# A change to a kernel

A Trainium2 kernel in raw Bass. Each change is traced through the code before it is run; then its result is given, and at the end why.

## The inputs

From the reference program:

~~~python
kernel_name = 'mk_decoder_preln_d2_seqx_r8_99a5a8'
~~~

The reference program's inputs, by name, type and shape:

~~~text
x: float32 [4, 256, 256]
ctx_2048: float32 [4, 256, 256]
itok_BxS_13_99985: int32 [4, 256]
L0_attn_Wqkv: float32 [256, 768]
L0_attn_Wo: float32 [256, 256]
L0_ffn_Wg: float32 [16, 256]
L0_ffn_W1: float32 [16, 176, 256]
L0_ffn_W3: float32 [16, 176, 256]
L0_ffn_W2: float32 [16, 256, 176]
L0_ffn_Ws1: float32 [352, 256]
L0_ffn_Ws3: float32 [352, 256]
L0_ffn_Ws2: float32 [256, 352]
L1_attn_w_qkv: float32 [768, 256]
L1_attn_w_proj: float32 [256, 256]
L1_ffn_w_gate: float32 [1024, 256]
L1_ffn_w_up: float32 [1024, 256]
L1_ffn_w_down: float32 [256, 1024]
L1_ffn_ln_weight: float32 [1024]
~~~

## The kernel

This version passes the check below. Parts that the changes do not touch are left out, as marked.

~~~python
from contextlib import ExitStack
import numpy as np
import concourse.bass as bass
from concourse import mybir
ALU = mybir.AluOpType
ACT = mybir.ActivationFunctionType
AX = mybir.AxisListType
F32 = mybir.dt.float32
F16 = mybir.dt.float16
BF16 = mybir.dt.bfloat16
I32 = mybir.dt.int32
U32 = mybir.dt.uint32
RADD = bass.bass_isa.ReduceOp.add
RMAX = bass.bass_isa.ReduceOp.max
P = 128
B, S, D = 4, 256, 256
T = B * S
KT = D // P
JT = S // P
H, HD = 16, 16
G4 = H // 4
QKV = 3 * D
# ... lines 23 to 26 left out
MOE_PAD = MOE_TILES * P
E1, F1 = 4, 256
HASH_TILES = E1 * F1 // P
VOCAB = 12500
# ... lines 31 to 34 left out
FP8_LEAST = 2.0 ** -6
FP8_ROUND = 1.5 * 2.0 ** 20
MASKED = -1e30
W_COLS = KT * MOE_PAD
W_SLICE = W_COLS // B
TERN = 2048
C_ID, C_QK, C_KQ, C_COS, C_SIN, C_SELH, C_PAD = 0, P, 2 * P, 3 * P, 3 * P + 32, 3 * P + 64, 3 * P + 80
C_COLS = C_PAD + 12
def constants():
# ... lines 44 to 46 left out
    c[:, C_QK:C_QK + P] = np.where(r[None, :] > r[:, None], MASKED, 0.0)
    c[:, C_KQ:C_KQ + P] = np.where(r[:, None] > r[None, :], MASKED, 0.0)
# ... lines 49 to 54 left out
    for row in (0, 16, 64, 80):
        c[row:row + 16, C_SELH:C_SELH + 16] = np.eye(16)
    c[:, C_PAD:C_PAD + 12] = -np.arange(2, 14, dtype=np.float32)
    return c
def selections():
# ... lines 60 to 64 left out
    sel1 = np.zeros((E1, E1 * F1), np.float16)
    for e in range(E1):
# ... lines 67 to 70 left out
        self.sem, self.per = sem, per
    def at(self, turn, k):
        return turn * self.per + k
def decoder(nc, x, tok, w0, wg, ctxT, w1, w3, w2, tern, lnw, const, ident16, sel0, sel1, out):
    ctx = ExitStack()
    with ctx:
        cursor = [-(-nc.sbuf_base // 32) * 32]
        def sb(name, shape, dt, at=None):
            size = int(np.prod(shape[1:])) * {F32: 4, F16: 2, BF16: 2, I32: 4}[dt]
            if at is None:
                at = cursor[0]
                cursor[0] += -(-size // 32) * 32
            t = nc.alloc_sbuf_tensor_at(name, shape, dt, offset=at)
            assert at + size <= nc.sbuf_usable_end, (name, at + size)
            return t
        def sig(name, per=1):
            return Signal(ctx.enter_context(nc.semaphore(name)), per)
        xs = sb("xs", [P, 2 * B, D], F32)
        cst = sb("cst", [P, C_COLS], F32)
        id16 = sb("id16", [P, P], F16)
        idb = sb("idb", [P, P], BF16)
        mask_qk = sb("mask_qk", [P, 4, P], BF16)
        mask_kq = sb("mask_kq", [P, 4, P], BF16)
        selh = sb("selh", [P, H, P], BF16)
        half = sb("half", [P, 11], F32)
        wt_at = cursor[0]
        w0h = sb("w0h", [P, 2080], F16)
        w0l = sb("w0l", [P, 2080], F16)
        c8 = sb("c8", [P, B, KT, D], F16)
# ... lines 100 to 102 left out
        csw = sb("csw", [P, B, KT, 2], F32)
        ch = sb("ch", [P, B, KT, D], F16)
        cl = sb("cl", [P, B, KT, D], F16)
        wh = [sb(f"w{n}h", [P, W_COLS], F16) for n in (1, 3, 2)]
        wl = [sb(f"w{n}l", [P, W_COLS], F16) for n in (1, 3, 2)]
# ... lines 108 to 114 stand in the diff
        yal = sb("yal", [P, KT, T], F16)
        qk_at = cursor[0]
        qTs, kTs = zip(*[(sb(f"qT{n}", [P, H // 2, S], F16), sb(f"kT{n}", [P, H // 2, S], F16)) for n in range(2)])
        sel0s = sb("sel0s", [33, MOE_PAD], F16, at=qk_at)
        p_at = cursor[0]
# ... lines 120 to 122 left out
        qst = sb("qst", [P, JT, H, 64], F16)
        kst = sb("kst", [P, JT, H, 64], F16)
        vts = [sb(f"vt{n}", [P, JT, H, 32], F32) for n in range(2)]
# ... lines 126 to 131 left out
        yTh = sb("yTh", [P, KT, S], F16)
        yTl = sb("yTl", [P, KT, S], F16)
# ... lines 134 to 138 left out
        nmx = sb("nmx", [P, JT, H], F32)
# ... lines 140 to 149 left out
        cmb = sb("cmb", [P, JT, KT, 2], F32)
# ... lines 151 to 158 left out
        gm = sb("gm", [P, JT, 12], F32)
# ... lines 160 to 163 left out
        mk = sb("mk", [P, JT, 20], F32)
# ... lines 165 to 168 left out
        cT = sb("cT", [33, T], F16)
        tki = sb("tki", [P, 2 * B], I32)
        tkf = sb("tkf", [P, 2 * B], F32)
        tge = sb("tge", [P, 2 * B, E1 + 1], F32)
        toh = sb("toh", [P, 2 * B, E1], F16)
        cT1 = sb("cT1", [E1, T], F16)
# ... lines 175 to 179 left out
        cam = sb("cam", [P, 16], F32)
# ... lines 181 to 185 left out
        sil = sb("sil", [P, 2, 512], F32, at=p_at)
        hb = sb("hb", [P, 2, 512], F32, at=p_at + 4096)
        hc = sb("hc", [P, 2, 512], F32, at=p_at + 8192)
        hh = sb("hh", [P, 2, 512], F16, at=st_at)
        hl = sb("hl", [P, 2, 512], F16, at=st_at + 2048)
# ... lines 191 to 199 stand in the diff
        fw = sb("fw", [P, 2, INNER], F32, at=w_at + 20480)
        fq = sb("fq", [P, 2, INNER], F16, at=w_at + 28672)
        fqT = sb("fqT", [P, 2, 8, P], F16, at=w_at + 32768)
        fsq = sb("fsq", [P, 2, INNER], BF16, at=w_at + 36864)
        ssq = sb("ssq", [P, 2], F32, at=w_at + 45056)
        sse = sb("sse", [P, 2], F32, at=w_at + 45088)
        rms = sb("rms", [P, 2], F32, at=w_at + 45120)
        ga = sb("ga", [P, 2], F32, at=w_at + 45152)
        gb = sb("gb", [P, 2], F32, at=w_at + 45184)
        gc = sb("gc", [P, 2], F32, at=w_at + 45216)
        gd = sb("gd", [P, 2], F32, at=w_at + 45248)
        ge = sb("ge", [P, 2], F32, at=w_at + 45280)
        gf = sb("gf", [P, 2], F32, at=w_at + 45312)
        gg = sb("gg", [P, 2, 2, JT], F32, at=w_at + 45344)
        ff = sb("ff", [P, 2, INNER], F32, at=w_at + 47424)
        fyT = sb("fyT", [P, 2, KT, S], F16, at=w_at + 45376)
        ps = ctx.enter_context(nc.psum_tensor("ps", [P, 8, 512], F32))
# ... lines 217 to 224 stand in the diff
        d_wst = sig("d_wst", 48)
        d_abs = [sig("d_abs0", 16), sig("d_abs1", 16)]
        d_sel0 = sig("d_sel0")
        d_ts = [sig("d_ts0", 16), sig("d_ts1", 16)]
        d_lnw = sig("d_lnw")
        d_out = sig("d_out", 16)
        k_pool = sig("k_pool")
        k_dve = sig("k_dve")
        w0_hi = sig("w0_hi")
        w0_lo = sig("w0_lo")
        c_amax = sig("c_amax")
        c_all = sig("c_all")
        c_done = sig("c_done")
        c_hi = sig("c_hi")
        c_lo = sig("c_lo")
        t_ok = sig("t_ok")
        t_T = sig("t_T")
# ... lines 242 to 281 left out
        cw_ok = sig("cw_ok")
# ... lines 283 to 309 left out
        x_v = x.rearrange("b (j p) d -> p b j d", p=P)
        out_v = out.rearrange("b (j p) d -> p b j d", p=P)
        xb = xs[:, :, :].rearrange("p (b j) d -> p b j d", b=B)
# ... lines 313 to 320 left out
            return 3 * B + (2 * b + 2 if b < B - 1 else 2 * B - 1)
        def q_head(b):
            return B + (2 * b - 1 if b else 0)
        def q_output(b):
# ... lines 325 to 341 stand in the diff
            load_slices(0)
            with sp.Fori(1, B) as b:
                sp.wait_ge(wst_lo.sem, b * 3)
                load_slices(b)
            sp.wait_ge(av_ok.sem, av_ok.at(B - 2, 4))
            sp.dma_start(sel0s[:, :], sel0).then_inc(d_sel0.sem, 16)
            sp.wait_ge(wst_lo.sem, 3 * B)
            for n in range(4):
                if n >= 2:
                    sp.wait_ge(abs_ok.sem, n - 1)
                sp.dma_start(tstage[:, n % 2, :], tern[:, n * TERN:(n + 1) * TERN]).then_inc(d_abs[n % 2].sem, 16)
            for n in range(4):
                sp.wait_ge(abs_ok.sem, n + 3 if n < 2 else 4)
                if n >= 2:
                    sp.wait_ge(tern_q.sem, n - 1)
                sp.dma_start(tstage[:, n % 2, :], tern[:, n * TERN:(n + 1) * TERN]).then_inc(d_ts[n % 2].sem, 16)
            sp.wait_ge(x_ok.sem, 2 * B + 2)
            sp.dma_start(lnwb[:, :], lnw[None, :].to_broadcast([P, INNER])).then_inc(d_lnw.sem, 16)
            with sp.Fori(0, B) as b:
                sp.wait_ge(f_add.sem, 2 * b + 2)
                sp.dma_start(out_v[:, bass.ds(b, 1)], xb[:, bass.ds(b, 1)]).then_inc(d_out.sem, 16)
            sp.wait_ge(d_out.sem, 16 * B)
        @block.gpsimd
        def _(g):
            def rsqrt_ln(ln):
                g.wait_ge(moments.sem, ln + 1)
                g.tensor_tensor(ve[:, :], mv[:, :, 1], half[:, 8:10], ALU.add).then_inc(veps.sem, 1)
                g.wait_ge(veps.sem, ln + 1)
                g.tensor_tensor(rstd[:, :], ve[:, :], half[:, 0:2], ALU.pow).then_inc(rstd_ok.sem, 1)
            def split_lo(b, n):
                g.wait_ge(wst_hi.sem, wst_hi.at(b, n + 1))
                g.tensor_tensor(wl[n][:, bass.ds(b * W_SLICE, W_SLICE)], stage[:, n, :],
                                wh[n][:, bass.ds(b * W_SLICE, W_SLICE)], ALU.subtract).then_inc(wst_lo.sem, 1)
# ... lines 375 to 384 left out
            g.memset(ctk[:, :, :], 1.0).then_inc(k_pool.sem, 1)
            g.wait_ge(k_pool.sem, 1)
            for vt in vts:
                g.memset(vt[:, :, :, HD:HD + 1], 1.0).then_inc(k_pool.sem, 1)
            rsqrt_ln(head(0))
            g.wait_ge(c_amax.sem, 1)
            g.partition_all_reduce(cam2[:, :], cam[:, :], P, RMAX).then_inc(c_all.sem, 1)
            g.wait_ge(d_ctx.sem, 16)
            g.tensor_scalar(ch[:, :, :, :], cs[:, :, :, :], 1.0, None, ALU.mult).then_inc(c_hi.sem, 1)
            g.wait_ge(c_hi.sem, 1)
            g.tensor_tensor(cl[:, :, :, :], cs[:, :, :, :], ch[:, :, :, :], ALU.subtract).then_inc(c_lo.sem, 1)
# ... lines 396 to 408 left out
            g.wait_ge(cw_ok.sem, B + 1)
            g.partition_all_reduce(aall[:, :], asum[:, :], P, RADD).then_inc(p_step.sem, 1)
            g.wait_ge(p_step.sem, 1)
            g.tensor_tensor(wsc[:, 2:5], aall[:, 2:8:2], aall[:, 3:8:2], ALU.add).then_inc(p_step.sem, 1)
# ... lines 413 to 415 left out
            g.tensor_scalar(wms[:, 1:2], aall[:, 1:2], 1.0 / (D * D), 1e-5, ALU.mult, ALU.max).then_inc(p_step.sem, 1)
# ... lines 417 to 420 left out
            for n in range(4):
# ... lines 422 to 424 left out
                for a, z, k in parts:
                    g.tensor_scalar(w[:, a:z], w[:, a:z], winv[:, k:k + 1], ROUND, ALU.mult, ALU.add).then_inc(p_step.sem, 1)
# ... lines 427 to 431 left out
                g.tensor_scalar(wt[:, n, :], w, -ROUND, None, ALU.add).then_inc(tern_q.sem, 1)
# ... lines 433 to 439 left out
            for t in range(2 * B):
# ... lines 441 to 445 left out
                for c in range(2):
                    g.wait_ge(f_h.sem, f_h.at(t, c + 1))
                    g.tensor_tensor(fw[:, j, c * 512:(c + 1) * 512], fh[:, j, c * 512:(c + 1) * 512],
                                    lnwb[:, c * 512:(c + 1) * 512], ALU.mult).then_inc(f_w.sem, 1)
                g.wait_ge(f_sq.sem, t + 1)
                g.tensor_tensor(sse[:, j:j + 1], ssq[:, j:j + 1], half[:, 10:11], ALU.add).then_inc(p_step.sem, 1)
# ... lines 452 to 454 left out
        def _(pe):
# ... lines 456 to 479 left out
            def stack(it, u):
# ... lines 481 to 487 left out
                src = (qst, kst)[u % 2]
# ... lines 489 to 566 left out
            def first_turn(it):
                if it < B:
                    turn32(y, y_ok.sem, head(it) + 1)
                else:
                    turn16(q_head(it - B))
            def project(it, j):
                if j == 0:
                    pe.wait_ge(f_lo.sem if it < B else q_ev.sem, (head(it) if it < B else q_head(it - B)) + 1)
                else:
                    pe.wait_ge(rope_ok.sem, rope_ok.at(it, 1))
                    pe.wait_ge(v_ok.sem, v_ok.at(it, 1))
                lh = lambda kt: yTh[:, kt, j * P:(j + 1) * P]
                ll = lambda kt: yTl[:, kt, j * P:(j + 1) * P]
                for bank, a, z in ((6, 0, 512), (7, 512, QKV)):
                    if it < B:
                        mm = three(ps[:, bank, 0:z - a], lh, ll, lambda kt: W(w0h, kt, a, z), lambda kt: W(w0l, kt, a, z))
                    else:
                        for kt in range(KT):
                            mm = pe.matmul(ps[:, bank, 0:z - a], lh(kt), wt[:, 0, kt * QKV + a:kt * QKV + z],
                                           start=(kt == 0), stop=(kt == 1))
                mm.then_inc(qkv_ok.sem, 1)
            def router_turned(b):
# ... lines 589 to 591 left out
                for j in range(JT):
                    mm = pe.transpose(bank16(6)[:, j * P:(j + 1) * P], ctk[:, j, :], id16[:, :])
# ... lines 594 to 596 left out
            def logits(b):
                pe.wait_ge(f_lo.sem, router(b) + 1)
                for j in range(JT):
                    t = b * S + j * P
                    mm = three(ps[:, 1, j * E0:(j + 1) * E0], lambda kt: yah[:, kt, t:t + P], lambda kt: yal[:, kt, t:t + P],
                               lambda kt: WG(w0h, kt), lambda kt: WG(w0l, kt))
                mm.then_inc(lg_ok.sem, 1)
            def phase_a(it, more, router_of=None):
                scores_exp(it, 0)
                scores_exp(it, 1)
                if more:
                    first_turn(it + 1)
# ... lines 609 to 611 left out
                if more:
                    project(it + 1, 0)
# ... lines 614 to 621 left out
                if more:
                    project(it + 1, 1)
# ... lines 624 to 640 left out
            def phase_b0(b, more):
                turn32(o, o_ok.sem, o_ok.at(b, 4))
                if b:
                    router_turned(b - 1)
                next_scores(b, more, (0, 1, 2))
# ... lines 646 to 651 stand in the diff
                mm.then_inc(att_ok.sem, 1)
                next_scores(b, more, (3,))
                turn16(b)
                next_scores(b, more, (4, 5))
                if b == 0:
                    pe.wait_ge(c_done.sem, 1)
                pe.wait_ge(q_ev.sem, b + 1)
                for j in range(JT):
                    for kt in range(KT):
                        mm = pe.matmul(ps[:, 6 + j, kt * D:(kt + 1) * D], yTh[:, kt, j * P:(j + 1) * P],
                                       c8[:, b, kt, :], start=True, stop=True)
# ... lines 663 to 665 left out
            def phase_b1(b, more):
# ... lines 667 to 672 left out
                for j in range(JT):
                    for kt in range(KT):
# ... lines 675 to 681 left out
            def experts(half_, tiles, first, gate, up, down, sel, weights):
                t0 = half_ * 512
                def inner(p, par, read):
                    if read is not None:
                        pe.wait_ge(e_hc.sem, read)
                    for w, bank, ready in ((gate, 2, e_a), (up, 4, e_b)):
                        if w is None:
                            continue
                        for m, (a, c) in enumerate(((0, 0), (0, 1), (1, 0))):
                            for kt in range(KT):
                                mm = pe.matmul(ps[:, bank + par, :], w(a, kt, p, par), (yah, yal)[c][:, kt, t0:t0 + 512],
                                               start=(m == 0 and kt == 0), stop=(m == 2 and kt == KT - 1))
# ... lines 694 to 710 left out
                        inner(p, par, 2 * p + (first + par - 1))
                        outer(p - 1, par, 2 * p + (first + par - 1), False)
                last = tiles // 2
                if tiles % 2:
                    inner(last, 0, first + tiles - 2)
# ... lines 716 to 737 stand in the diff
            for b in range(B):
                phase_a(b, b < B - 1, b - 1 if b else None)
                phase_b0(b, b < B - 1)
            router_norm_turned(B - 1)
            logits(B - 1)
            router_turned(B - 1)
            pe.wait_ge(wst_lo.sem, 3 * B)
            pe.wait_ge(cw_ok.sem, B + 1)
# ... lines 746 to 755 left out
            first_turn(B)
            for j in range(JT):
                project(B, j)
# ... lines 759 to 768 left out
            for half_ in range(2):
                if half_:
                    pe.wait_ge(x_ok.sem, 3 * B + 3)
                experts(half_, HASH_TILES, 2 * MOE_TILES + half_ * HASH_TILES,
                        lambda a, kt, p, par: cflat[a][:, bass.ds(p * 512 + (kt * D + par * P), P)], None,
                        lambda a, p, par: cflat[a][:, bass.ds(p * 512 + par * D, D)],
                        lambda p, par: sel1s[:, bass.ds(p * 256 + par * P, P)], cT1)
            def gate_up(t):
                b, j = divmod(t, 2)
                pe.wait_ge(q_ev.sem, 3 * B + b + 1)
                for c in range(2):
# ... lines 780 to 782 left out
                    for w in range(2):
                        for kt in range(KT):
# ... lines 785 to 788 left out
            def rounded_turned(b):
                pe.wait_ge(q_ok.sem, 3 * B + b + 1)
                for kt in range(KT):
                    for j in range(JT):
                        mm = pe.transpose(bank16(6)[:, kt * S + j * P:kt * S + (j + 1) * P],
                                          qq[:, j, kt * P:(kt + 1) * P], id16[:, :])
                mm.then_inc(q_T.sem, 1)
            def down(t):
                b, j = divmod(t, 2)
                pe.wait_ge(f_q.sem, t + 1)
                for c in range(8):
                    mm = pe.transpose(bank16(6)[:, c * P:(c + 1) * P], fq[:, j, c * P:(c + 1) * P], id16[:, :])
# ... lines 801 to 813 left out
                if t < 2 * B - 1:
                    gate_up(t + 1)
                if t:
                    down(t - 1)
# ... lines 818 to 828 stand in the diff
            def quantised(turn):
                act.wait_ge(q_T.sem, turn + 1)
                act.activation(yTh[:, :, :], bank16(7)[:, 0:KT * S].rearrange("p (k t) -> p k t", k=KT),
                               ACT.Copy).then_inc(q_ev.sem, 1)
            def stacks(it, j):
                act.wait_ge(rope_ok.sem, rope_ok.at(it, j + 1))
                q = rr[:, j, 0:D].rearrange("p (h c) -> p h c", h=H)
                k = rr[:, j, D:2 * D].rearrange("p (h c) -> p h c", h=H)
                for slot in range(2):
                    act.activation(qst[:, j, :, slot * HD:(slot + 1) * HD], q, ACT.Copy)
                    last = act.activation(kst[:, j, :, 2 * slot * HD:(2 * slot + 1) * HD], k, ACT.Copy)
                last.then_inc(qk_hi.sem, 1)
                act.activation(vts[it % 2][:, j, :, 0:HD], ps[:, 7, 0:D].rearrange("p (h c) -> p h c", h=H), ACT.Copy,
                               scale=1.0 if it < B else scal[:, j:j + 1]).then_inc(v_ok.sem, 1)
            def turned_queries(it, u):
                act.wait_ge(st_T.sem, st_T.at(it, 2 * u + 1))
                act.activation(qTs[it % 2][:, 4 * u:4 * u + 4, :], bank16(6)[:, :].rearrange("p (a t) -> p a t", a=4),
                               ACT.Copy).then_inc(st_a.sem, 1)
            def maxima_high(it):
                act.wait_ge(mx_ok.sem, mx_ok.at(it, 12))
                for j in range(JT):
                    last = act.activation(mtok[:, j, :, 0:H], nmx[:, j, None, :].to_broadcast([P, 2, H]), ACT.Copy)
                last.then_inc(m_hi.sem, 1)
            def maxima_turned(it):
                act.wait_ge(m_T.sem, m_T.at(it, 1))
                act.activation(mT[:, :], bank16(0, BF16)[:, 0:S], ACT.Copy).then_inc(m_ok.sem, 1)
            def exponentials(it, n):
# ... lines 856 to 858 left out
                for par in range(2):
                    dst = pk1[n // 3][:, par, :] if n % 3 == 0 else pk0[:, n % 3 - 1, par, :]
                    act.activation(dst, ps[:, 2 + 2 * (n % 2) + par, :], ACT.Exp,
                                   scale=float(HD) ** -0.5).then_inc(p_ok.sem, 1)
            def first_turn(it):
                if it < B:
                    split_hi(head(it), yTh[:, :, :])
                else:
                    quantised(q_head(it - B))
# ... lines 868 to 872 left out
            def router_turned(b):
                act.wait_ge(cw_T.sem, b + 1)
                act.activation(cT[:, b * S:(b + 1) * S], bank16(6)[0:33, 0:S], ACT.Copy).then_inc(cw_ok.sem, 1)
            def slices(b, n):
                act.wait_ge(d_wst.sem, 48 * b + 48)
                act.activation(wh[n][:, b * W_SLICE:(b + 1) * W_SLICE], stage[:, n, :], ACT.Copy).then_inc(wst_hi.sem, 1)
            def phase_a(it, more, router_of=None):
                exponentials(it, 0)
                exponentials(it, 1)
                if more:
                    first_turn(it + 1)
# ... lines 884 to 889 left out
                if more:
                    stacks(it + 1, 0)
                exponentials(it, 4)
                if more:
                    stacks(it + 1, 1)
                exponentials(it, 5)
                if more:
# ... lines 897 to 905 stand in the diff
                maxima_turned(it)
            start(0)
            for b in range(B):
                more = b < B - 1
# ... lines 910 to 931 left out
            def tile(n, par, recycled):
# ... lines 933 to 937 left out
                act.activation(hh[:, par, :], hc[:, par, :], ACT.Copy).then_inc(e_hi.sem, 1)
            def experts(tiles, first, parts=()):
# ... lines 940 to 948 left out
                for part in parts[2:]:
                    magnitudes(part)
# ... lines 951 to 963 left out
            def rounded_turned(b):
                act.wait_ge(q_T.sem, 3 * B + b + 1)
                act.activation(fyT[:, b % 2, :, :], bank16(6)[:, 0:KT * S].rearrange("p (k t) -> p k t", k=KT),
                               ACT.Copy).then_inc(q_ev.sem, 1)
# ... lines 968 to 973 left out
            def squares(t):
                j = t % 2
                act.wait_ge(f_h.sem, f_h.at(t, 2))
                act.activation(fsq[:, j, :], fh[:, j, :], ACT.Square, scale=float(INNER) ** -0.5,
                               accum_out=ssq[:, j:j + 1]).then_inc(f_sq.sem, 1)
            def down(t):
                act.wait_ge(f_qT.sem, t + 1)
                act.activation(fqT[:, t % 2, :, :], bank16(6)[:, :].rearrange("p (c t) -> p c t", c=8),
                               ACT.Copy).then_inc(f_ev.sem, 1)
# ... lines 983 to 998 left out
        def _(dve):
            start, count = [0], [0]
            sites = [0]
            def alone():
                dve.tensor_copy(idle[:, sites[0]:sites[0] + 1], cst[:, 0:1])
                sites[0] += 1
            def link(ins):
                count[0] += 1
# ... lines 1007 to 1033 stand in the diff
                    last = dve.bn_stats(st[:, j, :], tile_of(b, j))
                last.then_inc(stats.sem, 1)
                dve.wait_ge(stats.sem, ln + 1)
                for j in range(JT):
                    last = dve.bn_aggr(mv[:, j, :], st[:, j, :])
                last.then_inc(moments.sem, 1)
            def normalised(ln, b, dst=y):
                dve.wait_ge(rstd_ok.sem, ln + 1)
                for j in range(JT):
                    last = TS(dst[:, j, :], tile_of(b, j), mv[:, j, 0:1], rstd[:, j:j + 1], ALU.subtract, ALU.mult)
                last.then_inc(y_ok.sem, 1)
                dve.wait_ge(y_ok.sem, ln + 1)
            def layer_norm(ln, b):
                moments_of(ln, b)
# ... lines 1048 to 1061 stand in the diff
            def int8(src, scales):
                link(dve.tensor_reduce(am[:, 0:2], src[:, :, :], AX.X, ALU.max, apply_absolute_value=True))
                link(TS(sf[:, 0:2], am[:, 0:2], 1e-5, None, ALU.max))
                TS(sd[:, 0:2], sf[:, 0:2], 1.0 / 127.0, None, ALU.mult)
                link(dve.reciprocal(ri[:, 0:2], sf[:, 0:2]))
                link(TS(sc[:, 0:2], ri[:, 0:2], 127.0, None, ALU.mult))
                for dst, w in scales:
                    TS(dst, sd[:, 0:2], wms[:, w:w + 1], None, ALU.mult)
                for j in range(JT):
                    last = TS(qf[:, j, :], src[:, j, :], sc[:, j:j + 1], ROUND, ALU.mult, ALU.add)
                link(last)
                TS(qq[:, :, :], qf[:, :, :], -ROUND, 127.0, ALU.add, ALU.min).then_inc(q_ok.sem, 1)
            def low_parts(it, j):
                dve.wait_ge(qk_hi.sem, qk_hi.at(it, j + 1))
                q = rr[:, j, 0:D].rearrange("p (h c) -> p h c", h=H)
                k = rr[:, j, D:2 * D].rearrange("p (h c) -> p h c", h=H)
                TT(qst[:, j, :, 2 * HD:3 * HD], q, qst[:, j, :, 0:HD], ALU.subtract)
                TT(kst[:, j, :, HD:2 * HD], k, kst[:, j, :, 0:HD], ALU.subtract).then_inc(qk_st.sem, 1)
            def turned_keys(it, u):
                dve.wait_ge(st_T.sem, st_T.at(it, 2 * u + 2))
                dve.tensor_copy(kTs[it % 2][:, 4 * u:4 * u + 4, :],
                                bank16(7)[:, :].rearrange("p (a t) -> p a t", a=4)).then_inc(st_d.sem, 1)
            def maximum(it, n):
# ... lines 1085 to 1087 left out
                for par in range(2):
                    dve.tensor_reduce(nmx[:, int(n % 3 > 0), first + par:first + 2 * heads:2],
                                      ps[:, 2 * (n % 3) + par, :].rearrange("p (h k) -> p h k", k=width),
                                      AX.X, ALU.max, negate=True).then_inc(mx_ok.sem, 1)
            def maxima_low(it):
                dve.wait_ge(m_hi.sem, m_hi.at(it, 1))
                for j in range(JT):
                    last = TT(mtok[:, j, :, H:2 * H], nmx[:, j, None, :].to_broadcast([P, 2, H]), mtok[:, j, :, 0:H], ALU.subtract)
# ... lines 1096 to 1099 left out
            def normal(it, grp):
# ... lines 1101 to 1103 left out
                for j in range(JT):
                    last = TT(o[:, j, 64 * grp:64 * grp + 64].rearrange("p (h c) -> p h c", h=4), heads[:, j, :, 0:HD],
                              rc[:, grp % 2, j, :, None].to_broadcast([P, 4, HD]), ALU.mult)
                last.then_inc(o_ok.sem, 1)
            def first_norm(it):
                layer_norm(head(it), it % B)
                if it >= B:
                    int8(y, [(scal[:, :], 0)])
# ... lines 1112 to 1114 left out
            def queries_keys(it, j):
                dve.wait_ge(qkv_ok.sem, qkv_ok.at(it, j + 1))
                if it < B:
                    qk = ps[:, 6, :].rearrange("p (h c) -> p h c", c=HD)
                    cosb = cst[:, None, C_COS + HD * j:C_COS + HD * (j + 1)].to_broadcast([P, 2 * H, HD])
                    TT(rA[:, :].rearrange("p (h c) -> p h c", c=HD), qk, cosb, ALU.mult)
                    pairs = lambda t: t.rearrange("p (h c two) -> p h c two", c=HD // 2, two=2)
                    for s_ in range(2):
                        sinb = cst[:, C_SIN + HD * j:C_SIN + HD * (j + 1)].rearrange("p (c two) -> p c two", two=2)[:, None, :, s_]
                        last = TT(pairs(rB[:, :])[:, :, :, s_], pairs(ps[:, 6, :])[:, :, :, 1 - s_],
                                  sinb.to_broadcast([P, 2 * H, HD // 2]), ALU.mult)
                    link(last)
                    TT(rr[:, j, :], rA[:, :], rB[:, :], ALU.add).then_inc(rope_ok.sem, 1)
                else:
                    TS(rr[:, j, :], ps[:, 6, :], scal[:, j:j + 1], None, ALU.mult).then_inc(rope_ok.sem, 1)
                dve.wait_ge(rope_ok.sem, rope_ok.at(it, j + 1))
            def router_norm(b):
                moments_of(router(b), b)
                normalised(router(b), b, yr)
            def router_low(b):
                split_lo(router(b), yal[:, :, b * S:(b + 1) * S], yah[:, :, b * S:(b + 1) * S], bank=0)
            def router_scores(b):
                dve.wait_ge(lg_ok.sem, b + 1)
                lg = ps[:, 1, 0:2 * E0].rearrange("p (j e) -> p j e", j=JT)
                link(dve.tensor_reduce(lnm[:, :], lg, AX.X, ALU.max, negate=True))
                TT(lgt[:, :, :], lg, lnm[:, :, None].to_broadcast([P, JT, E0]), ALU.add).then_inc(lg_d.sem, 1)
            def router_groups(b):
                dve.wait_ge(lg_ex.sem, b + 1)
                link(dve.tensor_reduce(lsm[:, :], lex[:, :, :], AX.X, ALU.add))
                link(dve.reciprocal(lrc[:, :], lsm[:, :]))
                link(TT(prob[:, :, :], lex[:, :, :], lrc[:, :, None].to_broadcast([P, JT, E0]), ALU.mult))
                link(dve.tensor_reduce(gm[:, :, 0:4], prob[:, :, :].rearrange("p j (g e) -> p (j g) e", g=4), AX.X, ALU.max))
                for j in range(JT):
                    last = dve.max(gt[:, j, :], gm[:, j, 0:8])
                link(last)
                link(dve.tensor_copy(gt[:, :, 2:8], gm[:, :, 4:10]))
                for j in range(JT):
                    last = dve.match_replace(gr[:, j, :], gt[:, j, :], gm[:, j, :], 0.0)
                link(last)
                link(TT(gs[:, :, :], gm[:, :, 0:4], gr[:, :, 0:4], ALU.is_gt))
                link(TS(gs1[:, :, :], gs[:, :, :], -1.0, None, ALU.add))
            def router_experts(b):
                for j in range(JT):
                    last = TT(cw[:, j, :].rearrange("p (g e) -> p g e", g=4), prob[:, j, :].rearrange("p (g e) -> p g e", g=4),
                              gs[:, j, :, None].to_broadcast([P, 4, 4]), ALU.mult)
                link(last)
                for j in range(JT):
                    last = TT(mk[:, j, 0:E0].rearrange("p (g e) -> p g e", g=4), cw[:, j, :].rearrange("p (g e) -> p g e", g=4),
                              gs1[:, j, :, None].to_broadcast([P, 4, 4]), ALU.add)
                link(last)
                for j in range(JT):
                    last = dve.max(tt[:, j, :], mk[:, j, 0:E0])
                link(last)
                link(dve.tensor_copy(tt[:, :, 4:8], mk[:, :, 16:20]))
                for j in range(JT):
                    last = dve.match_replace(mr[:, j, :], tt[:, j, :], mk[:, j, :], 0.0)
                link(last)
                link(TT(cw[:, :, :], mk[:, :, 0:E0], mr[:, :, 0:E0], ALU.subtract))
                link(dve.tensor_copy(ctk[:, :, 0:E0], cw[:, :, :]))
                TT(ctk[:, :, E0:2 * E0], cw[:, :, :], ctk[:, :, 0:E0], ALU.subtract).then_inc(ctk_ok.sem, 1)
            def phase_a(it, more, router_of=None):
# ... lines 1176 to 1181 stand in the diff
                    first_low(it + 1)
                if routes:
                    router_low(router_of)
                if more:
# ... lines 1186 to 1194 stand in the diff
                    queries_keys(it + 1, 1)
                    low_parts(it + 1, 0)
                normal(it, 1)
                if more:
# ... lines 1199 to 1204 stand in the diff
                if more:
# ... lines 1206 to 1211 stand in the diff
                for n in ns:
# ... lines 1213 to 1222 stand in the diff
                    turned_keys(it, u)
                for n in range(6):
# ... lines 1225 to 1236 stand in the diff
                dve.wait_ge(att_ok.sem, b + 1)
                TT(xj(b), xj(b), ps[:, 6, :].rearrange("p (j d) -> p j d", j=JT), ALU.add).then_inc(x_ok.sem, 1)
                dve.wait_ge(x_ok.sem, 2 * b + 1)
                moments_of(context(b), b)
                next_maxima(b, more, (2,))
                normalised(context(b), b)
                four = lambda t: t[:, :, :].rearrange("p j (k c) -> p (j k) c", k=KT)
                link(dve.tensor_reduce(am[:, 0:4], four(y), AX.X, ALU.max, apply_absolute_value=True))
                link(TS(sf[:, 0:4], am[:, 0:4], 1e-4, None, ALU.max))
                TS(sd[:, 0:4], sf[:, 0:4], 1.0 / FP8_MAX, None, ALU.mult)
                link(dve.reciprocal(ri[:, 0:4], sf[:, 0:4]))
                link(TS(sc[:, 0:4], ri[:, 0:4], FP8_MAX, None, ALU.mult))
                link(TT(four(qf), four(y), sc[:, 0:4, None].to_broadcast([P, 4, P]), ALU.mult))
                to_e4m3(qq[:, :, :].rearrange("p j d -> p (j d)"), qf[:, :, :].rearrange("p j d -> p (j d)"),
                        rA[:, :], rB[:, :]).then_inc(q_ok.sem, 1)
                next_maxima(b, more, (3, 4, 5))
                for j in range(JT):
                    last = TT(cmb[:, j, :, :], sd[:, 2 * j:2 * j + 2, None].to_broadcast([P, KT, 2]), csw[:, b, :, :], ALU.mult)
# ... lines 1255 to 1258 left out
                scaled = rr[:, :, :].rearrange("p j (k n c) -> p (j k n) c", k=KT, n=2)
                link(TT(scaled, ps[:, 6:8, :].rearrange("p j (k n c) -> p (j k n) c", k=KT, n=2),
                        cmb[:, :, :, :].rearrange("p j k n -> p (j k n)")[:, :, None].to_broadcast([P, 8, P]), ALU.mult))
                link(TT(xj(b), xj(b), rr[:, :, 0:D], ALU.add))
                TT(xj(b), xj(b), rr[:, :, D:2 * D], ALU.add).then_inc(x_ok.sem, 1)
# ... lines 1264 to 1272 left out
            def tile(n, par, up):
# ... lines 1274 to 1276 left out
                TT(hb[:, par, :], sil[:, par, :], ps[:, (4 if up else 2) + par, :], ALU.mult).then_inc(e_hb.sem, 1)
                dve.wait_ge(e_hb.sem, n + 1)
                dve.wait_ge(e_c.sem, n + 1)
                TT(hc[:, par, :], hb[:, par, :], ps[:, 6 + par, :], ALU.mult).then_inc(e_hc.sem, 1)
                dve.wait_ge(e_hi.sem, n + 1)
                TT(hl[:, par, :], hc[:, par, :], hh[:, par, :], ALU.subtract).then_inc(e_lo.sem, 1)
            def experts(tiles, first, up, half_):
# ... lines 1284 to 1292 left out
                TT(xh, xh, ps[:, 0:2, :].rearrange("p a c -> p (a c)"), ALU.add).then_inc(x_ok.sem, 1)
# ... lines 1294 to 1321 left out
            def hidden(t):
                b, j = divmod(t, 2)
                for c in range(2):
# ... lines 1325 to 1328 left out
                    dve.scalar_tensor_tensor(fh[:, j, cols], ps[:, 2 * (u % 3) + 1, :], gg[:, b % 2, 1, j:j + 1],
                                             fs[:, j, cols], ALU.mult, ALU.mult).then_inc(f_h.sem, 1)
# ... lines 1331 to 1334 left out
            def rounded(t):
# ... lines 1336 to 1343 left out
                TS(fq[:, j, :], ff[:, j, :], -ROUND, 127.0, ALU.add, ALU.min).then_inc(f_q.sem, 1)
            def added(t):
                b, j = divmod(t, 2)
                dve.wait_ge(f_dn.sem, t + 1)
                dve.scalar_tensor_tensor(tile_of(b, j), ps[:, 7, 0:D], gf[:, j:j + 1], tile_of(b, j),
                                         ALU.mult, ALU.add).then_inc(f_add.sem, 1)
# ... lines 1350 to 1405 left out
~~~

## The check

Each version is built for the chip and then run in the instruction-level simulator with its race detector on. The run must end, and the outputs must be finite and agree with the reference within bounds. A version can fail by a data race, a semaphore race, a deadlock, NaN or inf, wrong values, a read of memory that it has not written, or a refusal by the build. The simulator fills memory that was never written with NaN and refuses most reads of bytes that still belong to an earlier tile.

## Change 1, to the kernel above

~~~diff
--- before.py
+++ after.py
@@ -108,7 +108,6 @@
         stage_at = cursor[0]
         stage = sb("stage", [P, 3, W_SLICE], F32)
         w0s = sb("w0s", [P, 2080], F32, at=stage_at)
-        cs = sb("cs", [P, B, KT, D], F32, at=stage_at + 8320)
         tstage = sb("tstage", [P, 2, TERN], F32, at=stage_at)
         sel1s = sb("sel1s", [E1, E1 * F1], F16)
         yah = sb("yah", [P, KT, T], F16)
@@ -191,9 +190,10 @@
         absj = sb("absj", [P, TERN], BF16, at=st_at + 4096)
         w_at = stage_at - 6 * 2 * W_COLS
         assert st_at + 8192 <= cursor[0]
-        cq = sb("cq", [P, B, KT, D], F32, at=w_at)
-        ce = sb("ce", [P, B, KT, D], F32, at=w_at + 8192)
-        cm = sb("cm", [P, B, KT, D], F32, at=w_at + 16384)
+        free_at = 4 * -(-W_SLICE // 2)
+        assert free_at + 4 * B * KT * D <= 2 * W_COLS
+        cs, cq, ce, cm = [sb(name, [P, B, KT, D], F32, at=w_at + n * 2 * W_COLS + free_at)
+                          for n, name in enumerate(("cs", "cq", "ce", "cm"))]
         lnwb = sb("lnwb", [P, INNER], F32, at=w_at)
         fs = sb("fs", [P, 2, INNER], F32, at=w_at + 4096)
         fh = sb("fh", [P, 2, INNER], F32, at=w_at + 12288)
@@ -217,8 +217,9 @@
         def bank16(n, dt=F16):
             return ps[:, n, :].bitcast(dt)
         ident = cst[:, C_ID:C_ID + P]
-        d_x = sig("d_x", 16)
+        d_x = sig("d_x")
         d_c = sig("d_c")
+        d_wqkv = sig("d_wqkv")
         d_w0 = sig("d_w0")
         d_ctx = sig("d_ctx")
         d_sel = sig("d_sel")
@@ -325,17 +326,17 @@
             return B + (2 * b + 2 if b < B - 1 else 2 * B - 1)
         @block.sync
         def _(sp):
-            sp.dma_start(xb, x_v).then_inc(d_x.sem, 16)
+            sp.dma_start(xb[:, 0:1], x_v[:, 0:1]).then_inc(d_x.sem, 16)
             sp.dma_start(cst[:, :], const).then_inc(d_c.sem, 16)
+            sp.dma_start(w0s[:, 0:KT * QKV], w0[:, 0:KT * QKV]).then_inc(d_wqkv.sem, 16)
             sp.dma_start(id16[:, :], ident16).then_inc(d_c.sem, 16)
-            sp.dma_start(w0s[:, 0:2048], w0).then_inc(d_w0.sem, 16)
+            sp.dma_start(xb[:, 1:B], x_v[:, 1:B]).then_inc(d_x.sem, 16)
+            sp.dma_start(w0s[:, KT * QKV:2048], w0[:, KT * QKV:2048]).then_inc(d_w0.sem, 16)
             sp.dma_start(w0s[:, 2048:2080], wg).then_inc(d_w0.sem, 16)
             sp.dma_start(cs[:, :, :, :], ctxT).then_inc(d_ctx.sem, 16)
             sp.dma_start(sel1s[:, :], sel1).then_inc(d_sel.sem, 16)
             sp.dma_start(tki[:, :], tok).then_inc(d_sel.sem, 16)
-            sp.wait_ge(w0_lo.sem, 1)
-            sp.wait_ge(c_lo.sem, 1)
-            sp.wait_ge(c_done.sem, 1)
+            sp.wait_ge(w0_lo.sem, 2)
             def load_slices(b):
                 for n, w in enumerate((w1, w3, w2)):
                     sp.dma_start(stage[:, n, :], w[:, bass.ds(b * W_SLICE, W_SLICE)]).then_inc(d_wst.sem, 16)
@@ -646,6 +647,8 @@
                 pe.wait_ge(f_lo.sem, context(b) + 1)
                 if b:
                     pe.wait_ge(cw_ok.sem, b + 1)
+                else:
+                    pe.wait_ge(w0_lo.sem, 2)
                 for j in range(JT):
                     mm = three(ps[:, 6, j * D:(j + 1) * D], lambda kt: yTh[:, kt, j * P:(j + 1) * P],
                                lambda kt: yTl[:, kt, j * P:(j + 1) * P], lambda kt: WO(w0h, kt), lambda kt: WO(w0l, kt))
@@ -716,22 +719,22 @@
                 for i in range(2 * last - 2, tiles):
                     outer(i // 2, i % 2, first + i + 1, i == tiles - 1)
             pe.wait_ge(d_c.sem, 32)
-            pe.wait_ge(k_dve.sem, 1)
-            pe.wait_ge(k_pool.sem, 3)
-            pe.wait_ge(t_ok.sem, 1)
-            for n in range(2 * B):
-                mm = pe.transpose(bank16(7)[0:E1, n * P:(n + 1) * P], toh[:, n, :], id16[:, :])
-            mm.then_inc(t_T.sem, 1)
-            pe.wait_ge(cw_ok.sem, 1)
             W = lambda t, kt, a, z: t[:, kt * QKV + a:kt * QKV + z]
             WO = lambda t, kt: t[:, 1536 + kt * D:1536 + (kt + 1) * D]
             WG = lambda t, kt: t[:, 2048 + kt * E0:2048 + (kt + 1) * E0]
+            first_turn(0)
             pe.wait_ge(w0_lo.sem, 1)
-            first_turn(0)
-            for j in range(JT):
-                project(0, j)
+            project(0, 0)
+            pe.wait_ge(t_ok.sem, 1)
+            for n in range(2 * B):
+                mm = pe.transpose(bank16(5)[0:E1, n * P:(n + 1) * P], toh[:, n, :], id16[:, :])
+            mm.then_inc(t_T.sem, 1)
+            project(0, 1)
             for u in range(4):
                 stack(0, u)
+            pe.wait_ge(k_dve.sem, 1)
+            pe.wait_ge(k_pool.sem, 3)
+            pe.wait_ge(cw_ok.sem, 1)
             for n in range(6):
                 scores_max(0, n)
             maxima_turned(0)
@@ -818,11 +821,7 @@
             down(2 * B - 1)
         @block.scalar
         def _(act):
-            act.wait_ge(d_w0.sem, 32)
-            act.activation(w0h[:, :], w0s[:, :], ACT.Copy).then_inc(w0_hi.sem, 1)
-            act.wait_ge(t_T.sem, 1)
-            act.activation(cT1[:, :], bank16(7)[0:E1, 0:T], ACT.Copy).then_inc(cw_ok.sem, 1)
-            act.wait_ge(k_pool.sem, 3)
+            first_cols = KT * QKV
             def split_hi(turn, dst, bank=7):
                 act.wait_ge(fT.sem, turn + 1)
                 act.activation(dst, ps[:, bank, :].rearrange("p (k t) -> p k t", k=KT), ACT.Copy).then_inc(f_hi.sem, 1)
@@ -897,9 +896,19 @@
                     turned_queries(it + 1, 0)
                     turned_queries(it + 1, 1)
             def start(it):
+                if it == 0:
+                    act.wait_ge(d_wqkv.sem, 16)
+                    act.activation(w0h[:, 0:first_cols], w0s[:, 0:first_cols], ACT.Copy).then_inc(w0_hi.sem, 1)
                 first_turn(it)
-                for j in range(JT):
-                    stacks(it, j)
+                if it == 0:
+                    act.wait_ge(d_w0.sem, 32)
+                    act.activation(w0h[:, first_cols:], w0s[:, first_cols:], ACT.Copy).then_inc(w0_hi.sem, 1)
+                    act.wait_ge(k_pool.sem, 3)
+                stacks(it, 0)
+                if it == 0:
+                    act.wait_ge(t_T.sem, 1)
+                    act.activation(cT1[:, :], bank16(5)[0:E1, 0:T], ACT.Copy).then_inc(cw_ok.sem, 1)
+                stacks(it, 1)
                 for u in range(2):
                     turned_queries(it, u)
                 maxima_high(it)
@@ -1007,27 +1016,17 @@
                 ins.then_inc(v_step.sem, 1)
                 dve.wait_ge(v_step.sem, start[0] + count[0])
             TT, TS = dve.tensor_tensor, dve.tensor_scalar
-            dve.wait_ge(d_c.sem, 32)
-            dve.tensor_copy(idb[:, :], ident)
-            dve.tensor_copy(mask_qk[:, :, :], cst[:, None, C_QK:C_QK + P].to_broadcast([P, 4, P]))
-            dve.tensor_copy(mask_kq[:, :, :], cst[:, None, C_KQ:C_KQ + P].to_broadcast([P, 4, P]))
-            dve.tensor_copy(gm[:, :, 4:12], cst[:, None, C_PAD:C_PAD + 8].to_broadcast([P, JT, 8]))
-            dve.tensor_copy(mk[:, :, 16:20], cst[:, None, C_PAD:C_PAD + 4].to_broadcast([P, JT, 4]))
-            dve.tensor_copy(selh[:, :, :], cst[:, C_SELH:C_SELH + H, None].to_broadcast([P, H, P])).then_inc(k_dve.sem, 1)
-            dve.wait_ge(d_sel.sem, 32)
-            dve.memset(tge[:, :, 0:1], 1.0)
-            dve.memset(tge[:, :, E1:E1 + 1], 0.0)
-            link(dve.tensor_copy(tkf[:, :], tki[:, :]))
-            for e in range(1, E1):
-                last = TS(tge[:, :, e], tkf[:, :], float(e * (VOCAB // E1)), None, ALU.is_ge)
-            link(last)
-            TT(toh[:, :, :], tge[:, :, 0:E1], tge[:, :, 1:E1 + 1], ALU.subtract).then_inc(t_ok.sem, 1)
-            dve.wait_ge(w0_hi.sem, 1)
-            TT(w0l[:, :], w0s[:, :], w0h[:, :], ALU.subtract).then_inc(w0_lo.sem, 1)
             def to_e4m3(out16, src, e, m):
-                link(TS(e.bitcast(U32), src.bitcast(U32), 0x7F800000, None, ALU.bitwise_and))
-                link(TS(m, e, FP8_LEAST, FP8_ROUND, ALU.max, ALU.mult))
-                link(TT(e, src, m, ALU.add))
+                for part in range(3):
+                    link(to_e4m3_part(out16, src, e, m, part))
+                return to_e4m3_part(out16, src, e, m, 3)
+            def to_e4m3_part(out16, src, e, m, part):
+                if part == 0:
+                    return TS(e.bitcast(U32), src.bitcast(U32), 0x7F800000, None, ALU.bitwise_and)
+                if part == 1:
+                    return TS(m, e, FP8_LEAST, FP8_ROUND, ALU.max, ALU.mult)
+                if part == 2:
+                    return TT(e, src, m, ALU.add)
                 return TT(out16, e, m, ALU.subtract)
             def moments_of(ln, b):
                 for j in range(JT):
@@ -1048,14 +1047,41 @@
                 normalised(ln, b)
             def tile_of(b, j):
                 return xs[:, bass.ds(2 * b + j, 1), :].rearrange("p a d -> p (a d)")
-            def context_e4m3():
+            def constants_made():
+                dve.wait_ge(d_c.sem, 32)
+                dve.tensor_copy(idb[:, :], ident)
+                dve.tensor_copy(mask_qk[:, :, :], cst[:, None, C_QK:C_QK + P].to_broadcast([P, 4, P]))
+                dve.tensor_copy(mask_kq[:, :, :], cst[:, None, C_KQ:C_KQ + P].to_broadcast([P, 4, P]))
+                dve.tensor_copy(gm[:, :, 4:12], cst[:, None, C_PAD:C_PAD + 8].to_broadcast([P, JT, 8]))
+                dve.tensor_copy(mk[:, :, 16:20], cst[:, None, C_PAD:C_PAD + 4].to_broadcast([P, JT, 4]))
+                dve.tensor_copy(selh[:, :, :], cst[:, C_SELH:C_SELH + H, None].to_broadcast([P, H, P])).then_inc(k_dve.sem, 1)
+            def token_experts():
+                dve.wait_ge(d_sel.sem, 32)
+                dve.memset(tge[:, :, 0:1], 1.0)
+                dve.memset(tge[:, :, E1:E1 + 1], 0.0)
+                link(dve.tensor_copy(tkf[:, :], tki[:, :]))
+                for e in range(1, E1):
+                    last = TS(tge[:, :, e], tkf[:, :], float(e * (VOCAB // E1)), None, ALU.is_ge)
+                link(last)
+                TT(toh[:, :, :], tge[:, :, 0:E1], tge[:, :, 1:E1 + 1], ALU.subtract).then_inc(t_ok.sem, 1)
+            def first_weights_low(part):
+                a, z = ((0, KT * QKV), (KT * QKV, 2080))[part]
+                dve.wait_ge(w0_hi.sem, part + 1)
+                TT(w0l[:, a:z], w0s[:, a:z], w0h[:, a:z], ALU.subtract).then_inc(w0_lo.sem, 1)
+            flat = lambda t: t[:, :, :, :].rearrange("p e k d -> p (e k d)")
+            def context_amax():
+                dve.wait_ge(d_ctx.sem, 16)
+                dve.tensor_reduce(cam[:, :], blocks(cs), AX.X, ALU.max, apply_absolute_value=True).then_inc(c_amax.sem, 1)
+            def context_scaled():
+                dve.wait_ge(c_all.sem, 1)
                 link(TS(cam[:, :], cam2[:, :], 1e-6, None, ALU.max))
                 TS(csw[:, :, :, :].rearrange("p e k n -> p (e k n)"), cam[:, :], 1.0 / FP8_MAX, None, ALU.mult)
                 link(dve.reciprocal(cri[:, :], cam[:, :]))
                 link(TS(cam2[:, :], cri[:, :], FP8_MAX, None, ALU.mult))
-                flat = lambda t: t[:, :, :, :].rearrange("p e k d -> p (e k d)")
                 link(TT(blocks(cq), blocks(cs), cam2[:, :, None].to_broadcast([P, 16, P]), ALU.mult))
-                to_e4m3(flat(c8), flat(cq), flat(ce), flat(cm)).then_inc(c_done.sem, 1)
+            def context_rounded(part):
+                link(to_e4m3_part(flat(c8), flat(cq), flat(ce), flat(cm), part)) if part < 3 else \
+                    to_e4m3_part(flat(c8), flat(cq), flat(ce), flat(cm), part).then_inc(c_done.sem, 1)
             def split_lo(turn, dst, high, bank=7):
                 dve.wait_ge(f_hi.sem, turn + 1)
                 TT(dst, ps[:, bank, :].rearrange("p (k t) -> p k t", k=KT), high, ALU.subtract).then_inc(f_lo.sem, 1)
@@ -1176,6 +1202,8 @@
                 routes = router_of is not None
                 if more:
                     first_norm(it + 1)
+                if it == 0:
+                    first_weights_low(1)
                 if routes:
                     router_norm(router_of)
                 if more:
@@ -1186,9 +1214,14 @@
                     queries_keys(it + 1, 0)
                 if routes:
                     router_scores(router_of)
+                if it == 0:
+                    context_scaled()
                 turned(it, 0)
                 turned(it, 1)
                 normal(it, 0)
+                if it == 0:
+                    context_rounded(0)
+                    context_rounded(1)
                 if routes:
                     router_groups(router_of)
                 if more:
@@ -1199,6 +1232,8 @@
                     low_parts(it + 1, 1)
                 if routes:
                     router_experts(router_of)
+                if it == 0:
+                    context_rounded(2)
                 if more:
                     turned_keys(it + 1, 0)
                 turned(it, 2)
@@ -1206,6 +1241,8 @@
                     turned_keys(it + 1, 1)
                 turned(it, 3)
                 normal(it, 2)
+                if it == 0:
+                    context_rounded(3)
                 normal(it, 3)
                 dve.wait_ge(o_ok.sem, o_ok.at(it, 4))
             def next_maxima(it, more, ns):
@@ -1213,10 +1250,20 @@
                     if more:
                         maximum(it + 1, n)
             def begin(it):
-                first_norm(it)
+                if it == 0:
+                    dve.wait_ge(d_x.sem, 16)
+                    moments_of(0, 0)
+                    constants_made()
+                    normalised(0, 0)
+                    token_experts()
+                    first_weights_low(0)
+                else:
+                    first_norm(it)
                 first_low(it)
-                for j in range(JT):
-                    queries_keys(it, j)
+                queries_keys(it, 0)
+                if it == 0:
+                    context_amax()
+                queries_keys(it, 1)
                 for j in range(JT):
                     low_parts(it, j)
                 for u in range(2):
@@ -1225,12 +1272,9 @@
                     maximum(it, n)
                 maxima_low(it)
             xj = lambda b: xs[:, bass.ds(2 * b, 2), :]
-            dve.wait_ge(d_ctx.sem, 16)
             blocks = lambda t: t[:, :, :, :].rearrange("p e k (n c) -> p (e k n) c", n=2)
-            dve.tensor_reduce(cam[:, :], blocks(cs), AX.X, ALU.max, apply_absolute_value=True).then_inc(c_amax.sem, 1)
             begin(0)
-            dve.wait_ge(c_all.sem, 1)
-            context_e4m3()
+            dve.wait_ge(d_x.sem, 32)
             def phase_b0(b, more):
                 split_lo(context(b), yTl[:, :, :], yTh[:, :, :])
                 next_maxima(b, more, (0, 1))
~~~

### Trace

1. The diff, in order.
 - `cs` leaves `stage_at + 8320`.
 - `cs, cq, ce, cm` move to `w_at + n * 2 * W_COLS + free_at`, inside `wh[0]`, `wh[1]`, `wh[2]`, `wl[0]`.
 - `d_x` gets per=1, and `d_wqkv` is new.
 - SP: `x` and `w0` are each loaded by two DMAs. The gate before `load_slices(0)` becomes `w0_lo >= 2`, and the `c_lo` and `c_done` waits go.
 - PE: `phase_b0(0)` waits `w0_lo >= 2`. The token transposes move from bank 7 to bank 5, after `project(0, 0)`.
 - ACT: `w0h` is made in two parts, and the `cT1` copy moves into `start(0)`.
 - DVE: the prologue becomes functions, `to_e4m3` is cut into parts, `begin(0)` is reordered, context work is spread through `phase_a(0)`, and `d_x >= 32` is waited after `begin(0)`.

2. Context buffers. `stage` follows six arrays of `2 * W_COLS` bytes, so `w_at` is the start of `wh[0]`. The order of allocation is `wh` 1, 3, 2, then `wl` 1, 3, 2, so n = 0..3 lands in `wh[0]`, `wh[1]`, `wh[2]`, `wl[0]`. `free_at = 4 * -(-W_SLICE // 2)` is at least `2 * W_SLICE` bytes, the fp16 size of slice 0. Each buffer takes 4*4*2*256 = 8192 bytes, and the assertion keeps it in its array. Does slice 0 overwrite `cs`? `wh[n][:, 0:W_SLICE]` ends at or below `free_at`, so the new gate without `c_lo` is enough for slice 0.

3. Slice 1 does overlap `cs`, `cq`, `ce` and `cm`. Its DMA goes to `stage` after `wst_lo >= 3`, and the write to `wh` is ACT's `slices(1, n)`. The places where ACT calls `slices` are in lines left out. PE waits `c_done` in `phase_b0(0)` before the context matmuls, so ACT work downstream of those matmuls is ordered behind the rounding. Pool's `cl` comes before its later `split_lo`, whose `wst_lo` increments SP waits for before it loads slice 1, but for ACT's write against DVE's rounding the printed lines do not settle the order. No fault is drawn from unseen lines.

4. `stage` and `w0s`. `load_slices(0)` overwrites `w0s`. Readers are ACT's two copies and DVE's two subtractions. `first_weights_low(1)` waits `w0_hi >= 2`, which ACT raises on its second copy, and then raises `w0_lo` to 2. SP's `wait_ge(w0_lo.sem, 2)` thus covers all four reads.

5. Split of `w0`. KT*QKV = 2*768 = 1536. `w0s[:, 0:1536]` signals `d_wqkv`, and ACT waits 16 on that semaphore, which has one DMA. Columns 1536:2048 and 2048:2080 share `d_w0`, waited at the full 32. `W(...)` reaches at most column 1535, covered by `w0_lo >= 1` before `project(0, 0)`. `WO` begins at 1536, covered by the new `w0_lo >= 2` for b = 0. `WG` is used after that on the same queue.

6. Could the start deadlock? DVE: moments, constants, normalise, `token_experts`, then `w0_hi >= 1`. ACT raises that after `d_wqkv` alone. PE then turns `y`; ACT and DVE make the halves; `project(0, 0)` raises `qkv_ok`. DVE raises `rope_ok`, and ACT's `stacks(0, 0)` raises `v_ok`. PE waits `t_ok` (already raised by `token_experts`), transposes, and goes to `project(0, 1)`, whose `rope_ok` and `v_ok` waits are met. ACT's `t_T` wait comes after `stacks(0, 0)`, and PE's transposes do not need `cT1`. The chain closes.

7. Bank 5. The transposes write fp16 2*B*128 = 1024 columns, exactly 2 KiB. ACT reads it after `t_T` and raises `cw_ok`. The next user is `scores_max`, banks 0 to 5, behind `pe.wait_ge(cw_ok.sem, 1)`. Banks 6 and 7 for `project` are separate.

8. Context chain. `context_amax` waits `d_ctx` and raises `c_amax`; Pool reduces `cam` into `cam2`; DVE waits `c_all` in `phase_a(0)`. Each part 0 to 2 of the rounding is linked, and part 3 raises `c_done`, which PE waits for only in `phase_b0(0)`. `blocks` and `flat` exist before their first call. Names and order hold.

9. The `x` load. SP issues `sp.dma_start(xb[:, 0:1], x_v[:, 0:1]).then_inc(d_x.sem, 16)`, then three DMAs, then `sp.dma_start(xb[:, 1:B], x_v[:, 1:B]).then_inc(d_x.sem, 16)`. No SP wait stands between them; the first is `wait_ge(w0_lo.sem, 2)`, farther down. Both are therefore in flight on one semaphore, with total 32. DVE's `begin(0)` does `dve.wait_ge(d_x.sem, 16)` and then `moments_of(0, 0)` reads `xs` tiles 0 and 1.

10. Does 16 imply that the first DMA landed? The Trainium skill's DMA page says that each participating engine posts its own +1, that completion is not FIFO per issuing engine, and that two DMAs in flight sharing a semaphore let a wait for the first be filled by the second's early increments. For example, 12 increments from batch 0 and 4 from batches 1..3 make 16 while 4 engines' partitions of batch 0 are missing. Is SP's queue an ordering? The same page denies it. Do the intervening `cst`, `w0s` and `id16` DMAs order them? They carry no wait.

11. Comparison with the other shared semaphores: `d_c` and `d_sel` are waited at 32, `d_w0` at 32, `d_wst` at 48 per trip with the next trip held by `wst_lo`, and `d_out` only at its full count. Overlapping stage loads waited singly use two semaphores each, `d_abs[0/1]` and `d_ts[0/1]`. Only `d_x` is waited at a partial count with further increments outstanding. The later `dve.wait_ge(d_x.sem, 32)` is sound for batches 1..3 but comes after the reads of batch 0.

12. Weighing. The fault is present on every run, since both DMAs are issued unconditionally before the wait can order them: the wait for 16 can be met by different increments. It is met at the first DVE wait, ahead of the undecided slice 1 question. If the detector took one queue's increments as ordered, the rest of the printed code would likely hold. The forecast is a semaphore race on `d_x`.

Verdict before the run: it fails with a semaphore race (chance of passing: 14 in 100).

### Result

The version failed with a semaphore race.

~~~text
SemaphoreRace: DVE (I-4480) waits for semaphore $100 d_x >= 16, which can be met by SP (I-178) (incremented it to 16) and also by SP (I-182) (incremented it to 32): on hardware the wait may pass after either.
~~~

## Trying a fix

Steps 9 and 10 found this fault: DVE's `d_x >= 16` can be met by SP I-178 (to 16) or I-182 (to 32), the two `x` loads. The second load needs its own semaphore, waited at 16 after `begin(0)`; the early load of batch 0 stays.

~~~diff
--- before.py
+++ after.py
@@ -219,4 +219,5 @@
         ident = cst[:, C_ID:C_ID + P]
         d_x = sig("d_x")
+        d_xr = sig("d_xr")
         d_c = sig("d_c")
         d_wqkv = sig("d_wqkv")
@@ -331,5 +332,5 @@
             sp.dma_start(w0s[:, 0:KT * QKV], w0[:, 0:KT * QKV]).then_inc(d_wqkv.sem, 16)
             sp.dma_start(id16[:, :], ident16).then_inc(d_c.sem, 16)
-            sp.dma_start(xb[:, 1:B], x_v[:, 1:B]).then_inc(d_x.sem, 16)
+            sp.dma_start(xb[:, 1:B], x_v[:, 1:B]).then_inc(d_xr.sem, 16)
             sp.dma_start(w0s[:, KT * QKV:2048], w0[:, KT * QKV:2048]).then_inc(d_w0.sem, 16)
             sp.dma_start(w0s[:, 2048:2080], wg).then_inc(d_w0.sem, 16)
@@ -1275,5 +1276,5 @@
             blocks = lambda t: t[:, :, :, :].rearrange("p e k (n c) -> p (e k n) c", n=2)
             begin(0)
-            dve.wait_ge(d_x.sem, 32)
+            dve.wait_ge(d_xr.sem, 16)
             def phase_b0(b, more):
                 split_lo(context(b), yTl[:, :, :], yTh[:, :, :])
~~~

Each of `d_x` and `d_xr` now has one DMA and a total of 16, so each wait names exactly one load. DVE reads batches 1 to 3 only after `begin(0)`, behind the `d_xr` wait. The patch costs one more semaphore, likely within the limit. The larger risk is a hidden second fault: slice 1 written over `cs`, `cq`, `ce` or `cm`, whose order rests partly on left-out lines. A pass is more likely than not. Chance of passing: 77 in 100.

The patched version passed the check.

The run confirms that the race on `d_x` is gone and that no second fault shows in the simulator; the patched version was not run on a chip. It cures the fault without added order: SP still issues both loads with no wait between them, so their overlap stays. The forecast's doubt about slice 1 rested partly on left-out lines; the layout passed as it stands. No printed line shows another place to mend.

## Why change 1 failed

A wait for a partial count of DMA increments is safe only if each increment that it does not count is ordered after the wait or after the counted ones; the second load's was neither. The Trainium skill's DMA page denies FIFO completion per issuing engine. Before the change one DMA loaded all of `x`, so `d_x` had no second incrementer. On a chip the wait could pass with some partitions of batch 0 not yet landed.

The trace in hindsight. Steps 9 and 10 decided it and hold. Step 11's contrast with `d_c`, `d_sel` and `d_w0`, all waited at 32, holds too.

Step 3 left the overwrite of `cs` and its companions by slice 1 open because ACT's calls of `slices` are left out. The patched version keeps that layout and passed, which settles it for the simulator only. Step 11's remark on `d_abs` and `d_ts` rests on consumers' waits that are left out.

To carry over. When one DMA load is split in two so that compute can start on the first part, check whether both parts still raise one semaphore while a wait asks for less than their sum; unless the second part's increment is ordered after that wait, or after the first part's full increment, each part needs its own semaphore or the wait must ask for the sum.
